# A change to a kernel

A Trainium2 kernel in raw Bass. Each change is traced through the code before it is run; then its result is given, and at the end why.

## The inputs

From the reference program:

~~~python
kernel_name = 'mk_xattn_ffn_d1_seqx_r4_6c2756'
~~~

The reference program's inputs, by name, type and shape:

~~~text
x: float32 [8, 256, 256]
ctx_1024: float32 [8, 256, 256]
L0_xattn_wq: float32 [256, 256]
L0_xattn_bq: float32 [256]
L0_xattn_wk: float32 [256, 256]
L0_xattn_bk: float32 [256]
L0_xattn_wv: float32 [256, 256]
L0_xattn_bv: float32 [256]
L0_ffn_wqkv: float32 [2, 256, 1536]
L0_ffn_q_scale: float32 [2, 64]
L0_ffn_k_scale: float32 [2, 64]
L0_ffn_wo: float32 [2, 512, 256]
L0_ffn_ln_g: float32 [2, 256]
L0_ffn_ln_b: float32 [2, 256]
L0_ffn_w1: float32 [2, 256, 1364]
L0_ffn_b1: float32 [2, 1364]
L0_ffn_w2: float32 [2, 682, 256]
L0_ffn_b2: float32 [2, 256]
~~~

## The kernel

This version passes the check below. Parts that the changes do not touch are left out, as marked.

~~~python
import math
from collections import namedtuple
from contextlib import ExitStack
import concourse.mybir as mybir
import numpy as np
ALU = mybir.AluOpType
ACT = mybir.ActivationFunctionType
F32 = mybir.dt.float32
F32R = mybir.dt.float32r
BF16 = mybir.dt.bfloat16
AX_X = mybir.AxisListType.X
P = 128
B, N, D = 8, 256, 256
T = N // P
KD = D // P
XH, XD = 16, D // 16
LAYERS = 2
H, HD = 8, 64
INNER = H * HD
HP = INNER // P
WINDOW = 128
HID = int(D * 4 * 2 / 3)
J = -(-HID // P)
HID_LAST = HID - (J - 1) * P
WHOLE = (J - 1) * P
HALF = P // 2
LAST = slice(HALF, HALF + HID_LAST)
VW = 32
MASKED = 1e30
BIGGEST = 3e38
GAP = 2
PAIRS_OF_TILES = 3
SLOTS = 4
X_SLOTS = 8
COLUMNS = (1, 0, 2)
EPS = 1e-5
NORM_FLOOR = 1e-12
# ... lines 38 to 60 left out
def in_slots(b):
    return np.broadcast_to(np.asarray(b).reshape(XH // 4, 4, 1, XD), (XH // 4, 4, VW // XD, XD)).reshape(XH // 4, P).T
def laid_out(inputs):
    arrays = {short: np.ascontiguousarray(inputs[name]) for short, name in INPUTS} | constants()
    columns = [in_slots(inputs["L0_xattn_bk"]), in_slots(inputs["L0_xattn_bq"]), arrays.pop("c_low"), arrays.pop("c_picks")]
    arrays["ctx"] = np.ascontiguousarray(np.swapaxes(arrays["ctx"], 1, 2))
    arrays["columns"] = np.ascontiguousarray(np.concatenate(columns, 1))
    return arrays
class Count:
    def __init__(self, sem, keys, by=1):
        self.sem, self.by = sem, by
        self.number = {key: i + 1 for i, key in enumerate(keys)}
    def of(self, *key):
        return self.sem, self.number.get(key, 0) * self.by
Kept = namedtuple("Kept", "ident mhalf floor eps unread zero_row yn table b1 b2 ln mask wqkv wo w1 w2 ident_in y_in table_ready small_in weights_in high low set_up base")
PIECES = ("k", "q", "v", "wo", "w1", "w2")
JOBS = LAYERS * B
def kept_tiles(nc, ctx):
    def sb(name, shape, dt):
        return ctx.enter_context(nc.sbuf_tensor("r_" + name, shape, dt))
    def sem(name):
        return ctx.enter_context(nc.semaphore("r_" + name))
    ident = sb("ident", [P, P], F32)
# ... lines 84 to 87 left out
    zero_row = sb("zero_row", [1, P], F32)
    yn = sb("yn", [P, 2, T, D], F32)
    table = sb("table", [P, LAYERS, 2, 2, T, HD], F32)
    b1 = sb("b1", [P, LAYERS, 2, J], F32)
    b2 = sb("b2", [P, LAYERS, D], F32)
    ln = sb("ln", [P, LAYERS, 2, KD], F32)
    mask = sb("mask", [P, PAIRS_OF_TILES * P], F32)
    def weights(name, shape):
        both = [sb(name + s, shape, F32R) for s in ("hi", "lo")]
        landing = nc.alloc_sbuf_tensor_at("r_" + name + "_landing", shape, F32, offset=nc.sbuf_base - 4 * shape[1] * shape[2])
        return both + [landing]
# ... lines 99 to 107 left out
def parts_of(kept, piece):
    if piece in "kqv":
        c = COLUMNS["kqv".index(piece)]
        return [[w[:, :, c * INNER:(c + 1) * INNER]] for w in kept.wqkv]
    if piece == "wo":
        return [[w[:, :, :]] for w in kept.wo]
    if piece == "w1":
        return [[w[:, :, 0:2 * WHOLE + HID_LAST], w[:, :, 2 * WHOLE + HALF:2 * WHOLE + HALF + HID_LAST]] for w in kept.w1]
    return [[w[:, 0:J - 1], w[0:HID_LAST, J - 1]] for w in kept.w2]
def fetch(engine, io, kept, piece, l):
    if piece in "kqv":
        c = COLUMNS["kqv".index(piece)]
        sources = [io["wqkv"][l].rearrange("(k p) n -> p k n", p=P)[:, :, c * INNER:(c + 1) * INNER]]
    elif piece == "wo":
        sources = [io[piece][l].rearrange("(k p) n -> p k n", p=P)]
    elif piece == "w1":
        source, landing = io["w1"][l].rearrange("(k p) n -> p k n", p=P), kept.w1[2]
        for c in range(2):
            engine.dma_start(landing[:, :, c * WHOLE:(c + 1) * WHOLE],
                             source[:, :, c * HID:c * HID + WHOLE]).then_inc(kept.weights_in["w1"].sem, 16)
            engine.dma_start(landing[:, :, 2 * WHOLE + c * HALF:2 * WHOLE + c * HALF + HID_LAST],
                             source[:, :, c * HID + WHOLE:(c + 1) * HID]).then_inc(kept.weights_in["w1"].sem, 16)
        return
    else:
        sources = [io["w2"][l, 0:(J - 1) * P].rearrange("(k p) n -> p k n", p=P), io["w2"][l, (J - 1) * P:HID]]
    for to, source in zip(parts_of(kept, piece)[2], sources):
        engine.dma_start(to, source).then_inc(kept.weights_in[piece].sem, 16)
def take_high(act, kept, piece, l):
    act.wait_ge(*kept.weights_in[piece].of(l))
    for to, _, landed in zip(*parts_of(kept, piece)):
        done = act.activation(to, landed, ACT.Copy)
    done.then_inc(kept.high[piece].sem, 1)
def take_low(pool, kept, piece, l):
    pool.wait_ge(*kept.high[piece].of(l))
    for taken, to, landed in zip(*parts_of(kept, piece)):
        done = pool.tensor_tensor(to, landed, taken.bitcast(F32), ALU.subtract)
    done.then_inc(kept.low[piece].sem, 1)
def load_vectors(sp, io, kept, turns, scale):
# ... lines 146 to 150 left out
    for l in range(LAYERS):
        for c, name in enumerate(("k_scale", "q_scale")):
            src = io[name][l]
            sp.dma_start(scale[:, l, c, 0], src.partition_broadcast(P)).then_inc(done, 16)
            sp.dma_start(scale[:, l, c, 1, 0:half], src[half:HD].partition_broadcast(P)).then_inc(done, 16)
            sp.dma_start(scale[:, l, c, 1, half:HD], src[0:half].partition_broadcast(P)).then_inc(done, 16)
        for c in range(2):
            src = io["b1"][l][c * HID:(c + 1) * HID]
# ... lines 159 to 161 left out
            sp.dma_start(kept.b1[LAST, l, c, J - 1:J], src[m:HID].rearrange("(p j) -> p j", j=1),
                         allow_slow_non_contiguous=True).then_inc(done, 16)
        sp.dma_start(kept.b2[:, l], io["b2"][l].partition_broadcast(P)).then_inc(done, 16)
        for c, name in enumerate(("ln_g", "ln_b")):
            sp.dma_start(kept.ln[:, l, c], io[name][l].rearrange("(k p) -> p k", p=P),
                         allow_slow_non_contiguous=True).then_inc(done, 16)
VECTORS = 5 + LAYERS * 13
CROSS = {
# ... lines 170 to 183 left out
LAYER = {
# ... lines 185 to 218 left out
SEAM = {'PE': (197, 1, 3), 'ACT': (102, 1, 1, 1, 1), 'DVE': (150, 1, 3), 'POOL': (46, 1, 1)}
def samples(engine):
    listed = [(stage, k + ahead, g) for k in range(-3, B + 2) for stage, ahead, g in CROSS[engine] if 0 <= k + ahead < B]
    if engine == "PE":
        listed.remove(("keys", 0, 0))
        listed.insert(listed.index(("turn_x", 0, 0)), ("keys", 0, 0))
    if engine == "DVE":
        listed.insert(listed.index(("low_x", 0, 0)), ("low_ctx", 0, 0))
    if engine == "POOL":
        listed.remove(("low_ctx", 0, 0))
    return listed
def jobs(engine):
    first = [("clear", 0, 0)] if engine == "POOL" else []
    return first + [(stage, k + ahead, g) for k in range(-4, JOBS + 4) for stage, ahead, g in LAYER[engine] if 0 <= k + ahead < JOBS]
def merged(engine):
    of = [[(0,) + item for item in (samples(engine) if engine in CROSS else [])], [(1,) + item for item in jobs(engine)]]
    listed = []
    for i, n in enumerate(SEAM.get(engine, ())):
        listed += of[i % 2][:n]
        del of[i % 2][:n]
    return listed + of[0] + of[1]
CROSS_RINGS = {"other": (0, 1, 2, 3, 4, 5, 6), "scores": (0, 1, 2, 3, 4, 5, 6), "sums": (7,)}
PER_MAX = 2
def cross_units(stage, s, g):
    if stage in ("keys", "queries", "values", "turn_x", "turn_max", "turn_out"):
        return [("other", (stage, s, g))]
    if stage == "max":
        return [("other", (stage, s, h)) for h in range(PER_MAX * g, PER_MAX * (g + 1))]
    if stage == "scores":
        return [("scores", (stage, s, h)) for h in range(4 * g, 4 * g + 4)]
    return [("sums", (stage, s, g // 2))] if stage == "sum" and g % 2 == 0 else []
LAYER_RINGS = dict.fromkeys(("turn_y", "project", "turn_qk", "scores", "turn_probs", "values", "output", "turn_h", "hidden"), (0, 1, 2, 3, 4, 5, 6)) | {"down": (7,)}
def layer_units(stage, j, g):
    if stage in ("turn_y", "project", "turn_qk", "turn_probs", "turn_h", "hidden"):
        return [(stage, (stage, j, g))]
    if stage == "scores":
        return [(stage, (stage, j, 2 * g)), (stage, (stage, j, 2 * g + 1))]
    if stage == "values" and g % 2 == 0:
        return [(stage, (stage, j, g // 2))]
    return [(stage, (stage, j, 0))] if stage in ("output", "down") and g == 0 else []
# ... lines 259 to 262 left out
        occupant, turn = {}, {}
# ... lines 264 to 272 left out
    def tile(self, phase, unit):
        return self.psum[self.units[phase, unit][0]]
    def wait_emptied(self, pe, phase, unit):
        occupied = self.units[phase, unit][1]
        if occupied:
            of, (stage, n, g) = occupied
            pe.wait_ge(*self.readers[of][stage](n, g))
def cross_attention(nc, io, dram, kept, banks, ctx):
    GROUPS = XH // 4
    def did(order, stage):
        return [(s, g) for name, s, g in samples(order) if name == stage]
    def heads(order, stage, count):
        return [(s, h) for s, g in did(order, stage) for h in range(count * g, count * (g + 1))]
    def sb(name, shape, dt):
        return ctx.enter_context(nc.sbuf_tensor("x_" + name, shape, dt))
    def sem(name):
        return ctx.enter_context(nc.semaphore("x_" + name))
    def count(name, keys, by=1):
        return Count(sem(name), keys, by)
    ident, ident_in = kept.ident, kept.ident_in
# ... lines 293 to 312 left out
    x1 = sb("x1", [P, 2, T, D], F32)
# ... lines 314 to 321 left out
    stats = sb("stats", [P, 2, 2, T, 6], F32)
    mv = sb("mv", [P, 2, 2, T, 2], F32)
# ... lines 324 to 326 left out
    rstd = sb("rstd", [P, 2, 2, T], F32)
# ... lines 328 to 340 left out
    x_in, xres_in, c_in, x1_out, y_out = [[count(f"{name}{b}", [(s,) for s in everyone if s % 2 == b], 16) for b in range(2)]
                                          for name in ("x_in", "xres_in", "c_in", "x1_out", "y_out")]
# ... lines 343 to 366 left out
    def bank(*unit):
        return banks.tile(0, unit)
    def full(*unit):
        return filled[banks.units[0, unit][0]].of(*unit)
    def fills(*unit):
        return filled[banks.units[0, unit][0]].sem
    def wait_for(engine, signal):
        if signal[1] > 0:
            engine.wait_ge(*signal)
    def wait_emptied(pe, *unit):
        banks.wait_emptied(pe, 0, unit)
    def ctx_split(s):
        return (lo_ctx_first, 1) if s == 0 else lo_ctx.of(s, 0)
    last = B - 1
# ... lines 381 to 387 left out
    def sync(sp):
        def load_x(s):
            if s < B:
                wait_for(sp, norm_ready[0].of(s - 2, 0))
                sp.dma_start(xin[:, s % 2], io["x"][s].rearrange("(t p) d -> p t d", p=P)).then_inc(x_in[s % 2].sem, 16)
        def load_ctx(s):
            if s < B:
                if s >= 2:
                    sp.wait_ge(*ctx_split(s - 2))
                sp.dma_start(cin[:, s % 2], io["ctx"][s].rearrange("(k p) n -> p k n", p=P)).then_inc(c_in[s % 2].sem, 16)
        def load_residual(s):
            if s < B:
                wait_for(sp, x1_ready.of(s - 2, T - 1))
                sp.dma_start(xres[:, s % 2], io["x"][s].rearrange("(t p) d -> p t d", p=P)).then_inc(xres_in[s % 2].sem, 16)
        def store(s):
            sp.wait_ge(*x1_ready.of(s, T - 1))
            sp.dma_start(dram["x1"][s].rearrange("(t p) d -> p t d", p=P), x1[:, s % 2]).then_inc(x1_out[s % 2].sem, 16)
            sp.wait_ge(*norm_ready[1].of(s, 0))
            sp.dma_start(dram["y"][s].rearrange("(t p) d -> p t d", p=P), y[:, s % 2]).then_inc(y_out[s % 2].sem, 16)
        load_x(0)
        sp.dma_start(ident[:, :], io["c_ident"]).then_inc(ident_in, 16)
        load_ctx(0)
        sp.dma_start(columns[:, :], io["columns"]).then_inc(columns_in, 16)
# ... lines 411 to 417 left out
        for s in everyone:
# ... lines 419 to 426 left out
            if s == B - 2:
                sp.wait_ge(kept.table_ready, 1)
                for b in range(2):
                    sp.wait_ge(*y_out[b].of(b))
                    sp.dma_start(kept.yn[:, b], dram["y"][b].rearrange("(t p) d -> p t d", p=P)).then_inc(kept.y_in[b].sem, 16)
            if s > 0:
                store(s - 1)
        store(B - 1)
    def tensor(pe):
        pe.wait_ge(ident_in, 16)
        def turn_in(s, kind, src):
            wait_emptied(pe, kind, s, 0)
            for d in range(KD):
                for t in range(T):
                    mm = pe.transpose(bank(kind, s, 0)[:, d * N + t * P:d * N + (t + 1) * P],
                                      src[:, s % 2, t, d * P:(d + 1) * P], ident[:, :])
            mm.then_inc(fills(kind, s, 0), 1)
        def project(s, g, kind, c):
            wait_emptied(pe, kind, s, g)
            for half in range(2):
                of = slice(4 * (2 * g + half), 4 * (2 * g + half) + 4)
                for i, (at, z) in enumerate(((hi, 0), (hi, 1), (lo, 0))):
                    for d in range(KD):
                        w = wslot[z][:, c, d, of].rearrange("p h s r -> p (h s r)")
                        mm = pe.matmul(bank(kind, s, g)[:, half * N:(half + 1) * N], w, at[:, s % 2, c, d],
                                       start=(i == 0 and d == 0), stop=(i == 2 and d == KD - 1))
            mm.then_inc(fills(kind, s, g), 1)
# ... lines 454 to 547 left out
    def scalar(act):
        def load_weights(c):
            act.dma_start(wraw[:, c], io[("wk", "wq", "wv")[c]].rearrange("(k p) n -> p k n", p=P)).then_inc(weights_in[c], 16)
        def high_weights(c):
            act.wait_ge(weights_in[c], 16)
            for s in range(2):
                done = act.activation(wslot[0][:, c, :, :, s], wraw[:, c].rearrange("p k (h r) -> p k h r", r=XD), ACT.Copy)
            done.then_inc(whi_ready, 1)
# ... lines 556 to 561 left out
        def step(stage, s, g):
            b = s % 2
            if stage in ("high_ctx", "high_x"):
                i, done = (0, hi_ctx) if stage == "high_ctx" else (1, hi_x)
                if s >= 2:
                    if i == 0:
                        act.wait_ge(*full("keys", s - 2, 1))
                        act.wait_ge(*full("values", s - 2, 0))
                    else:
                        act.wait_ge(*full("queries", s - 2, 1))
                act.wait_ge(*(c_in[b].of(s) if i == 0 else full("turn_x", s, 0)))
                act.activation(hi[:, b, i], cin[:, b] if i == 0 else bank("turn_x", s, 0)[:, :].rearrange("p (k t) -> p k t", k=KD),
                               ACT.Copy).then_inc(done.sem, 1)
                if s == 0 and i == 0:
                    high_weights(1)
                    act.wait_ge(weights_in[2], 16)
                    act.activation(wv[0][:, :, :], wraw[:, 2], ACT.Copy).then_inc(whi_ready, 1)
                    act.wait_ge(columns_in, 16)
                    act.activation(sel[:, :, :], picks.unsqueeze(2).to_broadcast([P, XH, P]), ACT.Copy).then_inc(sel_cast, 1)
                    act.wait_ge(low_ready, 1)
            if stage == "high_k":
                if s >= 2:
                    act.wait_ge(*full("scores", s - 2, 8 * g + 7))
                act.wait_ge(*full("keys", s, g))
                for half in range(2):
                    c = 2 * g + half
                    done = act.activation(khi[:, b, c], bank("keys", s, g)[:, half * N:(half + 1) * N], ACT.Identity,
                                          bias=bias[:, 0, c:c + 1])
                done.then_inc(k_high.sem, 1)
            if stage == "high_q":
                wait_for(act, q_low.of(s - 1, g))
                act.wait_ge(*full("queries", s, g))
                for half in range(2):
                    c = 2 * g + half
                    done = act.activation(qlow[:, c], bank("queries", s, g)[:, half * N:(half + 1) * N], ACT.Identity,
                                          scale=low[:, 0:1], bias=low_bias[:, c:c + 1])
                done.then_inc(q_high.sem, 1)
            if stage == "low_max":
                wait_for(act, mrow_ready.of(s - 1, 0))
                act.wait_ge(*full("turn_max", s, 0))
                act.activation(mlow[:, :], bank("turn_max", s, 0)[:, 0:N], ACT.Copy, scale=low[:, 0:1]).then_inc(mlow_ready.sem, 1)
            if stage == "exp":
                wait_for(act, probs_used.of(s, g - 2) if g >= 2 else probs_used.of(s - 1, g + 2))
                for h in range(4 * g, 4 * g + 4):
                    act.wait_ge(*full("scores", s, h))
                    act.activation(probs[:, h % X_SLOTS, :], bank("scores", s, h)[:, :],
                                   ACT.Exp, scale=XD ** -0.5).then_inc(probs_ready.sem, 1)
            if stage == "copy_out":
                if s == 0 and g == 0:
                    act.wait_ge(wlo_ready, 3)
                if s >= 2:
                    act.wait_ge(*full("turn_out", s - 2, 1))
                act.wait_ge(*probs_used.of(s, 2 * g + 1))
                act.activation(oT[:, b, 2 * g:2 * g + 2], bank("sum", s, g)[:, :].rearrange("p (g t) -> p g t", g=2),
                               ACT.Copy).then_inc(oT_ready.sem, 1)
                if g == 1 and 0 < s <= len(PIECES):
                    take_high(act, kept, PIECES[s - 1], 0)
        return step
    def gpsimd(pool):
# ... lines 621 to 623 left out
        pool.memset(kept.eps[:, :], EPS).then_inc(kept.set_up, 1)
        pool.memset(kept.zero_row[:, :], 0.0).then_inc(kept.set_up, 1)
        pool.memset(eps[:, :], EPS).then_inc(set_up, 1)
        pool.memset(zeros[:, :], 0.0).then_inc(set_up, 1)
# ... lines 628 to 633 left out
        def root(s, i):
            b = s % 2
            pool.wait_ge(*var_ready[i].of(s, 0))
            pool.tensor_tensor(veps[:, b, i], mv[:, b, i, :, 1], eps[:, :], ALU.add).then_inc(eps_added[i].sem, 1)
            pool.wait_ge(*eps_added[i].of(s, 0))
            pool.tensor_tensor(rstd[:, b, i], veps[:, b, i], mhalf[:, :], ALU.pow).then_inc(rstd_ready[i].sem, 1)
        def normalise(s, i, src, dst):
            b = s % 2
            pool.tensor_tensor(dst[:, b], src[:, b], mv[:, b, i, :, 0].unsqueeze(2).to_broadcast([P, T, D]),
                               ALU.subtract).then_inc(centred[i].sem, 1)
            pool.wait_ge(*centred[i].of(s, 0))
            pool.wait_ge(*rstd_ready[i].of(s, 0))
            pool.tensor_tensor(dst[:, b], dst[:, b], rstd[:, b, i].unsqueeze(2).to_broadcast([P, T, D]),
                               ALU.mult).then_inc(norm_ready[i].sem, 1)
        def step(stage, s, g):
            b = s % 2
            if stage == "norm_in":
                root(s, 0)
                if s >= 2:
                    pool.wait_ge(*full("turn_x", s - 2, 0))
                normalise(s, 0, xin, xn)
            if stage == "low_ctx":
                pool.wait_ge(*hi_ctx.of(s, 0))
                pool.tensor_tensor(lo[:, b, 0], cin[:, b], hi[:, b, 0].bitcast(F32), ALU.subtract).then_inc(lo_ctx.sem, 1)
            if stage == "spread":
                if s >= 1:
                    pool.wait_ge(*full("turn_max", s - 1, 0))
                pool.wait_ge(*max_ready.of(s, XH - 1))
                pool.tensor_tensor(nm8[:, :, :, :], nm[:, b].unsqueeze(2).to_broadcast([P, T, 8, XH]),
                                   zeros[:, :].unsqueeze(1).unsqueeze(1).to_broadcast([P, T, 8, XH]),
                                   ALU.add).then_inc(spread.sem, 1)
            if stage == "residual":
                pool.wait_ge(*xres_in[b].of(s))
                pool.wait_ge(*att_ready.of(s, g))
                pool.tensor_tensor(x1[:, b, g], x1[:, b, g], xres[:, b, g], ALU.add).then_inc(x1_ready.sem, 1)
            if stage == "norm_out":
                root(s, 1)
                wait_for(pool, y_out[b].of(s - 2))
                normalise(s, 1, x1, y)
                if s == 0:
                    pool.wait_ge(kept.small_in, 16 * VECTORS)
                    for l in range(LAYERS):
                        for c in range(2):
                            for i in range(2):
                                last = pool.tensor_tensor(kept.table[:, l, c, i], turns[:, c, i],
                                                          scale[:, l, c, i].unsqueeze(1).to_broadcast([P, T, HD]), ALU.mult)
                    last.then_inc(kept.table_ready, 1)
                if 0 < s <= len(PIECES):
                    take_low(pool, kept, PIECES[s - 1], 0)
        return step
    def vector(dve):
        def low_weights(c):
            dve.wait_ge(whi_ready, c + 1)
            for s in range(2):
                done = dve.tensor_tensor(wslot[1][:, c, :, :, s], wraw[:, c].rearrange("p k (h r) -> p k h r", r=XD),
                                         wslot[0][:, c, :, :, s].bitcast(F32), ALU.subtract)
            done.then_inc(wlo_ready, 1)
        dve.wait_ge(set_up, 5)
        def statistics(s, i, src):
            b = s % 2
            for t in range(T):
                done = dve.bn_stats(stats[:, b, i, t], src[:, b, t])
            done.then_inc(stats_ready[i].sem, 1)
            dve.wait_ge(*stats_ready[i].of(s, 0))
            dve.tensor_copy(carrier[:, :], stats[:, b, i, :, 0])
            for t in range(T):
                done = dve.bn_aggr(mv[:, b, i, t], stats[:, b, i, t])
            done.then_inc(var_ready[i].sem, 1)
        def low_half(s, g, kind, c, high, to):
            for half in range(2):
                i = 2 * g + half
                done = dve.scalar_tensor_tensor(to[:, s % 2, i], bank(kind, s, g)[:, half * N:(half + 1) * N],
                                                bias[:, c, i:i + 1], high[:, i].bitcast(F32), ALU.add, ALU.subtract)
            return done
# ... lines 708 to 771 left out
    return {"SP": sync, "PE": tensor, "ACT": scalar, "POOL": gpsimd, "DVE": vector}, freed
def layers(nc, io, dram, out, kept, banks, freed, ctx):
    def did(order, *stages):
        return [(j, g) for name, j, g in jobs(order) if name in stages]
    TURNS = ((1, 0), (0, 0), (1, 1), (0, 1))
    at = {"next": kept.base}
    def sb(name, shape, dt):
        offset = at["next"]
        at["next"] += -(-4 * math.prod(shape[1:]) // 32) * 32
        return nc.alloc_sbuf_tensor_at("l_" + name, shape, dt, offset=offset)
    def sem(name):
        return ctx.enter_context(nc.semaphore("l_" + name))
    def count(name, keys, by=1):
        return Count(sem(name), keys, by)
    def of_half(name, done, by):
        return [count(f"{name}{b}", [(j,) for j in done if j % 2 == b], by) for b in range(2)]
    ident, yn, table, b1, b2, ln, mask = kept.ident, kept.yn, kept.table, kept.b1, kept.b2, kept.ln, kept.mask
    wqkv, wo, w1, w2 = kept.wqkv, kept.wo, kept.w1, kept.w2
    mhalf, floor, eps, unread, zero_row = kept.mhalf, kept.floor, kept.eps, kept.unread, kept.zero_row
    yT = [sb("yT" + s, [P, 2, 2 * (N + GAP)], F32R) for s in ("hi", "lo")]
    ssq = sb("ssq", [P, 2, T, 2, H], F32)
# ... lines 793 to 796 left out
    qk = sb("qk", [P, 2, 4, HP, N], F32R)
    probs = sb("probs", [P, H, PAIRS_OF_TILES * P], F32)
    nm = sb("nm", [P, 2, H, T], F32)
    total = sb("total", [P, 2, H, T], F32)
    share = sb("share", [P, 2, H, T], F32)
    stats = sb("stats", [P, 2, T, 6], F32)
    mv = sb("mv", [P, 2, T, 2], F32)
    veps = sb("veps", [P, 2, T], F32)
    carrier = sb("carrier", [P, T], F32)
    rstd = sb("rstd", [P, 2, T], F32)
    probsT = sb("probsT", [P, SLOTS, PAIRS_OF_TILES * P], F32)
    y1 = sb("y1", [P, 2, T, D], F32)
    h = sb("h", [P, 2, T, D], F32)
    x1 = sb("x1", [P, T, D], F32)
    zT = [sb("zT" + s, [P, 2, KD, N], F32R) for s in ("hi", "lo")]
    gate = sb("gate", [P, 2, N], F32)
    u = [sb("u" + s, [P, J, N], F32R) for s in ("hi", "lo")]
    uf = sb("uf", [P, 2, N], F32)
    q, k = [[qk[:, :, 2 * i + s] for s in range(2)] for i in range(2)]
    cleared, taken = sem("cleared"), sem("taken")
    filled = {i: count(f"filled{i}", keys) for i, keys in banks.filled_by[1].items()}
    yT_hi, yT_lo = count("yT_hi", did("ACT", "high_y")), count("yT_lo", did("DVE", "low_y"))
    sq_ready, ssq_sum = count("sq_ready", did("ACT", "square")), count("ssq_sum", did("DVE", "sum_squares"))
    floored, terms_ready = count("floored", did("DVE", "floor")), count("terms_ready", did("DVE", "rotate"))
    swapped, norm_ready = count("swapped", did("DVE", "rotate")), count("norm_ready", did("POOL", "power"))
# ... lines 822 to 838 left out
    out_ready = count("out_ready", [key for key in did("POOL", "add_x1") if key[0] >= B])
    shifted, y_out = of_half("shifted", range(JOBS), 5 * 16), of_half("y_out", range(B), 16)
# ... lines 841 to 849 left out
    def bank(*unit):
        return banks.tile(1, unit)
    def full(*unit):
        return filled[banks.units[1, unit][0]].of(*unit)
    def fills(*unit):
        return filled[banks.units[1, unit][0]].sem
    def wait_for(engine, signal):
        if signal[1] > 0:
            engine.wait_ge(*signal)
    def wait_emptied(pe, *unit):
        banks.wait_emptied(pe, 1, unit)
    def wait_freed(engine, what):
        for signal in freed[what]:
            engine.wait_ge(*signal)
    def halves(tile, b):
        return tile[:, b].rearrange("p (d c) -> p d c", d=2)[:, :, 0:N]
    def scaled(j):
        return bank("turn_h", j, 0)[:, :].rearrange("p (d t) -> p d t", d=KD)
    products = ((0, 0), (0, 1), (1, 0))
    def sync(sp):
        def step(stage, j, _):
            l, b = j // B, j % 2
            if stage == "load_y" and j >= 2:
                sp.wait_ge(*y1_ready.of(j - 2, 0))
                if l > 0:
                    sp.wait_ge(*y_out[b].of(j - B))
                sp.dma_start(yn[:, b], dram["y"][j].rearrange("(t p) d -> p t d", p=P)).then_inc(kept.y_in[b].sem, 16)
            if stage == "shift":
                if j == 0:
                    wait_freed(sp, "all")
                sp.wait_ge(*y1_ready.of(j, 0))
                if j >= 2:
                    sp.wait_ge(*(y_out[b].of(j - 2) if j - 2 < B else out_ready.of(j - 2, 0)))
                s = shifted[b].sem
                sp.dma_start(h[:, b, :, 0:P], y1[:, b, :, 0:P]).then_inc(s, 16)
                sp.dma_start(h[1:113, b, :, P:D], y1[0:112, b, :, P:D]).then_inc(s, 16)
                sp.dma_start(h[113:P, b, :, P:D], y1[112:P - 1, b, :, P:D]).then_inc(s, 16)
                sp.dma_start(h[0:1, b, 1, P:D], y1[P - 1:P, b, 0, P:D]).then_inc(s, 16)
                sp.dma_start(h[0:1, b, 0, P:D], zero_row[:, :]).then_inc(s, 16)
            if stage == "fetch_wo" and j == B - 1:
                sp.wait_ge(*y1_ready.of(j, 0))
                fetch(sp, io, kept, "wo", 1)
            if stage == "fetch_w2" and j == B - 1:
                sp.wait_ge(*y2_ready.of(j, 0))
                fetch(sp, io, kept, "w2", 1)
            if stage == "load_x1" and l > 0:
                wait_for(sp, out_out.of(j - 1))
                sp.dma_start(x1[:, :, :], dram["x1"][j - B].rearrange("(t p) d -> p t d", p=P)).then_inc(x1_in.sem, 16)
            if stage == "store_y" and l == 0:
                sp.wait_ge(*y2_ready.of(j, 0))
                sp.dma_start(dram["y"][B + j].rearrange("(t p) d -> p t d", p=P), h[:, b]).then_inc(y_out[b].sem, 16)
            if stage == "store_out" and l > 0:
                sp.wait_ge(*out_ready.of(j, 0))
                sp.dma_start(out[j - B].rearrange("(t p) d -> p t d", p=P), x1[:, :, :]).then_inc(out_out.sem, 16)
        return step
    def tensor(pe):
        def turn(kind, j, src):
            wait_emptied(pe, kind, j, 0)
            for d in range(KD):
                for t in range(T):
                    mm = pe.transpose(bank(kind, j, 0)[:, d * N + t * P:d * N + (t + 1) * P],
                                      src[:, j % 2, t, d * P:(d + 1) * P], ident[:, :])
            mm.then_inc(fills(kind, j, 0), 1)
        def step(stage, j, g):
            l, b = j // B, j % 2
            if stage == "turn_y":
                pe.wait_ge(*kept.y_in[b].of(j))
                turn("turn_y", j, yn)
            if stage == "project":
                t, c = g // 3, g % 3
                if g == 0:
                    if j == 0:
                        pe.wait_ge(cleared, 2)
                    pe.wait_ge(*yT_lo.of(j, 0))
                if t == 0 and j % B == 0:
                    pe.wait_ge(*kept.low["kqv"[c]].of(l))
                wait_emptied(pe, "project", j, g)
                for e, (x, w) in enumerate(products):
                    for d in range(KD):
                        at = t * P + (0 if d == 0 else N + GAP - 1)
                        mm = pe.matmul(bank("project", j, g)[:, :], yT[x][:, b, at:at + P],
                                       wqkv[w][:, d, COLUMNS[c] * INNER:(COLUMNS[c] + 1) * INNER],
                                       start=(e == 0 and d == 0), stop=(e == 2 and d == KD - 1))
                mm.then_inc(fills("project", j, g), 1)
            if stage == "turn_qk":
                c, half = TURNS[g]
                if half == 0:
                    pe.wait_ge(*(k_ready.of(j, T - 1) if c == 0 else q_sum.of(j, T - 1)))
                wait_emptied(pe, "turn_qk", j, g)
                for pr in range(2):
# ... lines 940 to 981 left out
                    if j % B == 0:
                        pe.wait_ge(*kept.low["wo"].of(l))
                    pe.wait_ge(*o_lo.of(j, 1))
                    wait_emptied(pe, "output", j, 0)
                for e, (x, w) in enumerate(products):
                    for p in range(HP):
                        mm = pe.matmul(bank("output", j, 0)[:, g * D:(g + 1) * D], k[x][:, b, p, g * P:(g + 1) * P], wo[w][:, p, :],
                                       start=(e == 0 and p == 0), stop=(e == 2 and p == HP - 1))
                if g == T - 1:
                    mm.then_inc(fills("output", j, 0), 1)
            if stage == "turn_h":
                pe.wait_ge(*h_ready.of(j, 0))
                turn("turn_h", j, h)
            if stage == "hidden":
                if g == 0:
                    if j % B == 0:
                        pe.wait_ge(*kept.low["w1"].of(l))
                    pe.wait_ge(*z_lo.of(j, 0))
                wait_emptied(pe, "hidden", j, g)
                for a in range(2 if g < J - 1 else 1):
                    for e, (w, x) in enumerate(products):
                        for d in range(KD):
                            c = a * WHOLE + g * P if g < J - 1 else 2 * WHOLE
                            mm = pe.matmul(bank("hidden", j, g)[:, a * N:(a + 1) * N], w1[w][:, d, c:c + P], zT[x][:, b, d],
                                           start=(e == 0 and d == 0), stop=(e == 2 and d == KD - 1))
                mm.then_inc(fills("hidden", j, g), 1)
            if stage == "down":
                if g == 0:
                    if j % B == 0:
                        pe.wait_ge(*kept.low["w2"].of(l))
                    wait_emptied(pe, "down", j, 0)
                pe.wait_ge(*u_lo.of(j, g))
                for t in range(T):
                    for e, (x, w) in enumerate(products):
                        mm = pe.matmul(bank("down", j, 0)[:, t * D:(t + 1) * D], u[x][:, g, t * P:(t + 1) * P], w2[w][:, g, :],
                                       start=(e == 0 and g == 0 and t == 0), stop=(e == 2 and g == J - 1), skip_group_check=True)
                mm.then_inc(u_used.sem if g < J - 1 else fills("down", j, 0), 1)
        return step
    def scalar(act):
        act.wait_ge(kept.set_up, 4)
        def step(stage, j, g):
            l, b = j // B, j % 2
            if stage == "high_y":
                if j == 0:
                    wait_freed(act, "queries")
                if j >= 2:
                    act.wait_ge(*full("project", j - 2, 5))
                act.wait_ge(*full("turn_y", j, 0))
                act.activation(halves(yT[0], b), bank("turn_y", j, 0)[:, :].rearrange("p (d t) -> p d t", d=KD),
                               ACT.Copy).then_inc(yT_hi.sem, 1)
            if stage == "square":
# ... lines 1033 to 1035 left out
                act.wait_ge(*full("project", j, 3 * t + c))
                wait_for(act, ssq_sum.of(j, g - 2) if g >= 2 else ssq_sum.of(j - 1, g + 2))
                act.activation(sq[:, c], bank("project", j, 3 * t + c)[:, :], ACT.Square).then_inc(sq_ready.sem, 1)
            if stage == "copy_v":
# ... lines 1040 to 1065 left out
            if stage == "exp":
# ... lines 1067 to 1069 left out
                for t in range(T):
                    at = slice(t * P, t * P + (t + 1) * P)
                    last = act.activation(probs[:, g, at], probs[:, g, at], ACT.Exp, scale=-1.0,
                                          bias=nm[:, b, g, t:t + 1], accum_out=total[:, b, g, t:t + 1])
                last.then_inc(exp_ready.sem, 1)
            if stage == "copy_turned":
                if j == 0 and g == 0:
                    wait_freed(act, "all")
                act.wait_ge(*full("turn_probs", j, g))
                wait_for(act, probsT_used.of(j, g // 2 - 2) if g >= 4 else probsT_used.of(j - 1, g // 2 + 2))
                act.activation(probsT[:, g % SLOTS, :], bank("turn_probs", j, g)[:, 0:PAIRS_OF_TILES * P],
                               ACT.Copy).then_inc(probsT_ready.sem, 1)
# ... lines 1082 to 1088 left out
            if stage == "gelu":
                rows, at = (slice(0, P), slice(N, 2 * N)) if g < J - 1 else (LAST, slice(0, N))
                act.wait_ge(*full("hidden", j, g))
                wait_for(act, uf_ready.of(j, g - 2) if g >= 2 else uf_ready.of(j - 1, g + J - 2))
                act.activation(gate[rows, g % 2], bank("hidden", j, g)[rows, at], ACT.Gelu,
                               bias=b1[rows, l, 1, g:g + 1]).then_inc(gate_ready.sem, 1)
            if stage == "high_u":
                r = P if g < J - 1 else HID_LAST
                if j >= 1:
                    act.wait_ge(*(u_used.of(j - 1, g) if g < J - 1 else full("down", j - 1, 0)))
                act.wait_ge(*uf_ready.of(j, g))
                act.activation(u[0][0:r, g], uf[0:r, g % 2], ACT.Copy).then_inc(u_hi.sem, 1)
        return step
    def gpsimd(pool):
        pool.wait_ge(kept.set_up, 4)
        def step(stage, j, g):
            l, b = j // B, j % 2
            if stage == "clear":
                wait_freed(pool, "queries")
                for i in range(2):
                    pool.memset(yT[i][:, :, N + GAP - 1:N + GAP].bitcast(F32), 0.0).then_inc(cleared, 1)
            if stage == "power":
                t, c = g // 2, g % 2
                pool.wait_ge(*floored.of(j, g))
                pool.tensor_tensor(rnorm[:, b, t, c], ssq[:, b, t, c], mhalf[:, :], ALU.pow).then_inc(norm_ready.sem, 1)
            if stage == "add_q":
                m = 4 * b + 2 * g + 1
                pool.wait_ge(*terms_ready.of(j, 2 * g + 1))
                pool.tensor_tensor(rot[:, m], rot[:, m], rot[:, 9], ALU.add).then_inc(q_sum.sem, 1)
            if stage == "scale_k":
                slot = rot[:, 4 * b + 2 * g].rearrange("p (h d) -> p h d", d=HD)
                pool.wait_ge(*norm_ready.of(j, 2 * g))
                pool.wait_ge(*k_sum.of(j, g))
                pool.tensor_tensor(slot, slot, rnorm[:, b, g, 0].unsqueeze(2).to_broadcast([P, H, HD]),
                                   ALU.mult).then_inc(k_ready.sem, 1)
            if stage == "divide":
                pool.wait_ge(*share_ready.of(j, g))
                for t in range(T):
                    p = probs[:, g, t * P:t * P + (t + 1) * P]
                    last = pool.tensor_tensor(p, p, share[:, b, g, t:t + 1].to_broadcast([P, (t + 1) * P]), ALU.mult)
                last.then_inc(probs_ready.sem, 1)
            if stage == "root":
                pool.wait_ge(*var_ready.of(j, 0))
                pool.tensor_tensor(veps[:, b], mv[:, b, :, 1], eps[:, :], ALU.add).then_inc(eps_added.sem, 1)
                pool.wait_ge(*eps_added.of(j, 0))
                pool.tensor_tensor(rstd[:, b], veps[:, b], mhalf[:, 0:T], ALU.pow).then_inc(rstd_ready.sem, 1)
            if stage == "add_bias":
                if j == 0:
                    wait_freed(pool, "all")
                    for i in range(2):
                        pool.memset(u[i][:, J - 1].bitcast(F32), 0.0).then_inc(cleared, 1)
                pool.wait_ge(*full("turn_h", j, 0))
                for t in range(T):
                    last = pool.tensor_tensor(h[:, b, t], y1[:, b, t], b2[:, l], ALU.add)
                last.then_inc(y1b_ready.sem, 1)
            if stage == "low_u":
                r = P if g < J - 1 else HID_LAST
                pool.wait_ge(*u_hi.of(j, g))
                pool.tensor_tensor(u[1][0:r, g], uf[0:r, g % 2], u[0][0:r, g].bitcast(F32), ALU.subtract).then_inc(u_lo.sem, 1)
            if stage == "add_x1" and l > 0:
                pool.wait_ge(*x1_in.of(j))
                pool.wait_ge(*y2_ready.of(j, 0))
                for t in range(T):
                    last = pool.tensor_tensor(x1[:, t], h[:, b, t], x1[:, t], ALU.add)
                last.then_inc(out_ready.sem, 1)
            if stage == "new_low" and j == B - 1:
                take_low(pool, kept, PIECES[g], 1)
        return step
    def vector(dve):
        dve.wait_ge(kept.set_up, 4)
        def step(stage, j, g):
            l, b = j // B, j % 2
            t, c = g // 2, g % 2
            if stage == "low_y":
                if j == 0:
                    wait_freed(dve, "queries")
                dve.wait_ge(*yT_hi.of(j, 0))
                dve.tensor_tensor(halves(yT[1], b), bank("turn_y", j, 0)[:, :].rearrange("p (d t) -> p d t", d=KD),
                                  halves(yT[0], b).bitcast(F32), ALU.subtract).then_inc(yT_lo.sem, 1)
            if stage == "sum_squares":
                dve.wait_ge(*sq_ready.of(j, g))
                dve.tensor_reduce(ssq[:, b, t, c], sq[:, c].rearrange("p (h d) -> p h d", d=HD),
                                  AX_X, ALU.add).then_inc(ssq_sum.sem, 1)
            if stage == "rotate":
                src = bank("project", j, 3 * t + c)[:, :].rearrange("p (h d) -> p h d", d=HD)
# ... lines 1174 to 1177 left out
                if j > 0 or t > 0:
                    dve.wait_ge(*(k_sum, q_sum)[c].of(*((j, 0) if t > 0 else (j - 1, 1))))
                dve.tensor_tensor(second[:, :, 0:half], src[:, :, half:HD],
                                  table[:, l, c, 1, t, 0:half].unsqueeze(1).to_broadcast([P, H, half]), ALU.mult)
# ... lines 1182 to 1191 left out
            if stage == "add_k":
                m = 4 * b + 2 * g
                dve.wait_ge(*terms_ready.of(j, 2 * g))
                dve.tensor_tensor(rot[:, m], bank("project", j, 3 * g)[:, :], rot[:, 8], ALU.add).then_inc(k_sum.sem, 1)
            if stage == "low_qk":
                if g == 0 and j < 2:
# ... lines 1198 to 1203 left out
            if stage == "max":
# ... lines 1205 to 1212 left out
                for t in range(T):
                    at = slice(t * P, t * P + (t + 1) * P)
                    last = dve.tensor_tensor_reduce(probs[:, g, at], bank("scores", j, g)[:, at], mask[:, at],
                                                    rnorm[:, b, t, 1, g:g + 1], BIGGEST, ALU.add, ALU.min, nm[:, b, g, t:t + 1])
                last.then_inc(max_ready.sem, 1)
            if stage == "invert":
                dve.wait_ge(*exp_ready.of(j, g))
# ... lines 1220 to 1222 left out
                dve.tensor_tensor(k[1][:, b, 2 * g:2 * g + 2], bank("values", j, g)[:, :].rearrange("p (r t) -> p r t", r=2),
                                  k[0][:, b, 2 * g:2 * g + 2].bitcast(F32), ALU.subtract).then_inc(o_lo.sem, 1)
            if stage == "add_y":
                if j == 0:
                    wait_freed(dve, "all")
                wait_for(dve, y1b_ready.of(j - 2, 0))
                dve.wait_ge(*full("output", j, 0))
                dve.tensor_tensor(y1[:, b], bank("output", j, 0)[:, :].rearrange("p (t d) -> p t d", t=T), yn[:, b],
                                  ALU.add).then_inc(y1_ready.sem, 1)
            if stage == "stats":
                dve.wait_ge(*shifted[b].of(j))
                for t in range(T):
                    last = dve.bn_stats(stats[:, b, t], h[:, b, t])
                last.then_inc(stats_ready.sem, 1)
                dve.wait_ge(*stats_ready.of(j, 0))
                dve.reciprocal(carrier[:, :], stats[:, b, :, 0])
                for t in range(T):
                    last = dve.bn_aggr(mv[:, b, t], stats[:, b, t])
                last.then_inc(var_ready.sem, 1)
            if stage == "norm":
                dve.wait_ge(*rstd_ready.of(j, 0))
                for t in range(T):
                    last = dve.tensor_scalar(h[:, b, t], h[:, b, t], mv[:, b, t, 0:1], rstd[:, b, t:t + 1],
                                             ALU.subtract, ALU.mult)
                last.then_inc(h_ready.sem, 1)
            if stage == "scale_z":
                dve.wait_ge(*full("turn_h", j, 0))
                for d in range(KD):
                    last = dve.tensor_scalar(scaled(j)[:, d], scaled(j)[:, d],
                                             ln[:, l, 0, d:d + 1], ln[:, l, 1, d:d + 1], ALU.mult, ALU.add)
                last.then_inc(z_ready.sem, 1)
            if stage == "low_z":
                dve.wait_ge(*z_hi.of(j, 0))
                dve.tensor_tensor(zT[1][:, b], scaled(j), zT[0][:, b].bitcast(F32), ALU.subtract).then_inc(z_lo.sem, 1)
            if stage == "gate_up":
                r, rows = (P, slice(0, P)) if g < J - 1 else (HID_LAST, LAST)
                dve.wait_ge(*gate_ready.of(j, g))
                wait_for(dve, u_lo.of(j, g - 2) if g >= 2 else u_lo.of(j - 1, g + J - 2))
                dve.scalar_tensor_tensor(uf[0:r, g % 2], bank("hidden", j, g)[0:r, 0:N], b1[rows, l, 0, g:g + 1],
                                         gate[rows, g % 2], ALU.add, ALU.mult).then_inc(uf_ready.sem, 1)
            if stage == "add_down":
                dve.wait_ge(*full("down", j, 0))
                dve.wait_ge(*y1b_ready.of(j, 0))
                dve.tensor_tensor(h[:, b], bank("down", j, 0)[:, :].rearrange("p (t d) -> p t d", t=T), h[:, b],
                                  ALU.add).then_inc(y2_ready.sem, 1)
        return step
    stored = [y_out[b].of(B - 2 + b) for b in range(2)] + [out_out.of(JOBS - 1)]
    return {"SP": sync, "PE": tensor, "ACT": scalar, "POOL": gpsimd, "DVE": vector, "stored": stored}
INPUTS = (("x", "x"), ("ctx", "ctx_1024"), ("wq", "L0_xattn_wq"), ("wk", "L0_xattn_wk"),
          ("wv", "L0_xattn_wv"), ("bv", "L0_xattn_bv"), ("wqkv", "L0_ffn_wqkv"),
          ("q_scale", "L0_ffn_q_scale"), ("k_scale", "L0_ffn_k_scale"), ("wo", "L0_ffn_wo"),
          ("ln_g", "L0_ffn_ln_g"), ("ln_b", "L0_ffn_ln_b"), ("w1", "L0_ffn_w1"), ("b1", "L0_ffn_b1"),
          ("w2", "L0_ffn_w2"), ("b2", "L0_ffn_b2"))
def build(nc, io, out):
    dram = {
        "x1": nc.dram_tensor("x1", (B, N, D), F32).ap(),
        "y": nc.dram_tensor("y", ((LAYERS + 1) * B, N, D), F32).ap(),
    }
    with ExitStack() as ctx:
        kept = kept_tiles(nc, ctx)
        banks = Banks([ctx.enter_context(nc.psum_tensor(f"ps{i}", [P, 512], F32)) for i in range(8)])
        cross, freed = cross_attention(nc, io, dram, kept, banks, ctx)
        layer = layers(nc, io, dram, out, kept, banks, freed, ctx)
        def both(name, engine):
            steps = cross[name](engine), layer[name](engine)
            for phase, stage, n, g in merged(name):
                steps[phase](stage, n, g)
        block = ctx.enter_context(nc.Block())
        @block.sync
        def _(sp):
            both("SP", sp)
            for done in layer["stored"]:
                sp.wait_ge(*done)
        @block.tensor
        def _(pe):
            both("PE", pe)
        @block.scalar
        def _(act):
            both("ACT", act)
        @block.gpsimd
        def _(pool):
            both("POOL", pool)
        @block.vector
        def _(dve):
            both("DVE", dve)
def kernel(**inputs):
    import concourse.bacc as bacc
    from concourse.bass_utils import run_bass_kernel_spmd
    nc = bacc.Bacc("TRN2", target_bir_lowering=False, num_devices=1)
    arrays = laid_out(inputs)
    io = {k: nc.dram_tensor("in_" + k, a.shape, mybir.dt.from_np(a.dtype), kind="ExternalInput").ap()
          for k, a in arrays.items()}
    out = nc.dram_tensor("out_dram", (B, N, D), F32, kind="ExternalOutput").ap()
    build(nc, io, out)
    r = run_bass_kernel_spmd(nc, [{"in_" + k: a for k, a in arrays.items()}], core_ids=[0])
    return r.results[0]["out_dram"]
~~~

## The check

Each version is built for the chip and then run in the instruction-level simulator with its race detector on. The run must end, and the outputs must be finite and agree with the reference within bounds. A version can fail by a data race, a semaphore race, a deadlock, NaN or inf, wrong values, a read of memory that it has not written, or a refusal by the build. The simulator fills memory that was never written with NaN and refuses most reads of bytes that still belong to an earlier tile.

## Change 1, to the kernel above

~~~diff
--- before.py
+++ after.py
@@ -806,7 +806,7 @@
     rstd = sb("rstd", [P, 2, T], F32)
     probsT = sb("probsT", [P, SLOTS, PAIRS_OF_TILES * P], F32)
     y1 = sb("y1", [P, 2, T, D], F32)
-    h = sb("h", [P, 2, T, D], F32)
+    h = sb("h", [P, 3, T, D], F32)
     x1 = sb("x1", [P, T, D], F32)
     zT = [sb("zT" + s, [P, 2, KD, N], F32R) for s in ("hi", "lo")]
     gate = sb("gate", [P, 2, N], F32)
@@ -877,15 +877,15 @@
             if stage == "shift":
                 if j == 0:
                     wait_freed(sp, "all")
+                if j >= 3:
+                    sp.wait_ge(*(y_out[1 - b].of(j - 3) if j - 3 < B else out_ready.of(j - 3, 0)))
+                s, c = shifted[b].sem, j % 3
+                sp.dma_start(h[0:1, c, 0, P:D], zero_row[:, :]).then_inc(s, 16)
                 sp.wait_ge(*y1_ready.of(j, 0))
-                if j >= 2:
-                    sp.wait_ge(*(y_out[b].of(j - 2) if j - 2 < B else out_ready.of(j - 2, 0)))
-                s = shifted[b].sem
-                sp.dma_start(h[:, b, :, 0:P], y1[:, b, :, 0:P]).then_inc(s, 16)
-                sp.dma_start(h[1:113, b, :, P:D], y1[0:112, b, :, P:D]).then_inc(s, 16)
-                sp.dma_start(h[113:P, b, :, P:D], y1[112:P - 1, b, :, P:D]).then_inc(s, 16)
-                sp.dma_start(h[0:1, b, 1, P:D], y1[P - 1:P, b, 0, P:D]).then_inc(s, 16)
-                sp.dma_start(h[0:1, b, 0, P:D], zero_row[:, :]).then_inc(s, 16)
+                sp.dma_start(h[1:113, c, :, P:D], y1[0:112, b, :, P:D]).then_inc(s, 16)
+                sp.dma_start(h[113:P, c, :, P:D], y1[112:P - 1, b, :, P:D]).then_inc(s, 16)
+                sp.dma_start(h[:, c, :, 0:P], y1[:, b, :, 0:P]).then_inc(s, 16)
+                sp.dma_start(h[0:1, c, 1, P:D], y1[P - 1:P, b, 0, P:D]).then_inc(s, 16)
             if stage == "fetch_wo" and j == B - 1:
                 sp.wait_ge(*y1_ready.of(j, 0))
                 fetch(sp, io, kept, "wo", 1)
@@ -897,7 +897,7 @@
                 sp.dma_start(x1[:, :, :], dram["x1"][j - B].rearrange("(t p) d -> p t d", p=P)).then_inc(x1_in.sem, 16)
             if stage == "store_y" and l == 0:
                 sp.wait_ge(*y2_ready.of(j, 0))
-                sp.dma_start(dram["y"][B + j].rearrange("(t p) d -> p t d", p=P), h[:, b]).then_inc(y_out[b].sem, 16)
+                sp.dma_start(dram["y"][B + j].rearrange("(t p) d -> p t d", p=P), h[:, j % 3]).then_inc(y_out[b].sem, 16)
             if stage == "store_out" and l > 0:
                 sp.wait_ge(*out_ready.of(j, 0))
                 sp.dma_start(out[j - B].rearrange("(t p) d -> p t d", p=P), x1[:, :, :]).then_inc(out_out.sem, 16)
@@ -1139,7 +1139,7 @@
                         pool.memset(u[i][:, J - 1].bitcast(F32), 0.0).then_inc(cleared, 1)
                 pool.wait_ge(*full("turn_h", j, 0))
                 for t in range(T):
-                    last = pool.tensor_tensor(h[:, b, t], y1[:, b, t], b2[:, l], ALU.add)
+                    last = pool.tensor_tensor(h[:, j % 3, t], y1[:, b, t], b2[:, l], ALU.add)
                 last.then_inc(y1b_ready.sem, 1)
             if stage == "low_u":
                 r = P if g < J - 1 else HID_LAST
@@ -1149,7 +1149,7 @@
                 pool.wait_ge(*x1_in.of(j))
                 pool.wait_ge(*y2_ready.of(j, 0))
                 for t in range(T):
-                    last = pool.tensor_tensor(x1[:, t], h[:, b, t], x1[:, t], ALU.add)
+                    last = pool.tensor_tensor(x1[:, t], h[:, j % 3, t], x1[:, t], ALU.add)
                 last.then_inc(out_ready.sem, 1)
             if stage == "new_low" and j == B - 1:
                 take_low(pool, kept, PIECES[g], 1)
@@ -1232,7 +1232,7 @@
             if stage == "stats":
                 dve.wait_ge(*shifted[b].of(j))
                 for t in range(T):
-                    last = dve.bn_stats(stats[:, b, t], h[:, b, t])
+                    last = dve.bn_stats(stats[:, b, t], h[:, j % 3, t])
                 last.then_inc(stats_ready.sem, 1)
                 dve.wait_ge(*stats_ready.of(j, 0))
                 dve.reciprocal(carrier[:, :], stats[:, b, :, 0])
@@ -1242,7 +1242,7 @@
             if stage == "norm":
                 dve.wait_ge(*rstd_ready.of(j, 0))
                 for t in range(T):
-                    last = dve.tensor_scalar(h[:, b, t], h[:, b, t], mv[:, b, t, 0:1], rstd[:, b, t:t + 1],
+                    last = dve.tensor_scalar(h[:, j % 3, t], h[:, j % 3, t], mv[:, b, t, 0:1], rstd[:, b, t:t + 1],
                                              ALU.subtract, ALU.mult)
                 last.then_inc(h_ready.sem, 1)
             if stage == "scale_z":
@@ -1263,7 +1263,7 @@
             if stage == "add_down":
                 dve.wait_ge(*full("down", j, 0))
                 dve.wait_ge(*y1b_ready.of(j, 0))
-                dve.tensor_tensor(h[:, b], bank("down", j, 0)[:, :].rearrange("p (t d) -> p t d", t=T), h[:, b],
+                dve.tensor_tensor(h[:, j % 3], bank("down", j, 0)[:, :].rearrange("p (t d) -> p t d", t=T), h[:, j % 3],
                                   ALU.add).then_inc(y2_ready.sem, 1)
         return step
     stored = [y_out[b].of(B - 2 + b) for b in range(2)] + [out_out.of(JOBS - 1)]
~~~

### Trace

1. The hunks, in order.
 - `h` grows from `[P, 2, T, D]` to `[P, 3, T, D]`, which adds T*D*4 = 2048 bytes per partition.
 - `shift`: the slot becomes `c = j % 3`. The reuse wait moves to job j-3, before `y1_ready`. The zero-row DMA goes first, and the other four DMAs follow `y1_ready`. All still increment `shifted[b]`.
 - `store_y` reads `h[:, j % 3]`.
 - `add_bias` writes `h[:, j % 3, t]` on POOL.
 - `add_x1` reads `h[:, j % 3, t]` on POOL.
 - `stats` reads `h[:, j % 3, t]` on DVE.
 - `norm` reads and writes `h[:, j % 3, t]` on DVE.
 - `add_down` reads and writes `h[:, j % 3]` on DVE.

2. Space. The tensors after `h` move up by 2048 bytes, since `sb` in `layers` allocates from `at["next"]`. The start `kept.base` and some allocations are left out, so the total cannot be formed. Growth is small. Moving the tensors also changes which cross-attention bytes they overlie. The printed guards are `wait_freed(..., "queries")` for the early tiles and `wait_freed(..., "all")` for the later users. `rnorm`, `rot` and the contents of `freed` are left out. `ssq` and `yT` lie before `h` or have unchanged order, so their addresses stay put where they precede `h`. After it come `x1`, `zT`, `gate`, `u` and `uf`, all used after the first `shift` or `add_y`, which wait for "all". `x1` is first filled in layer 1. No fault appears in the printed lines.

3. `shift` for the first trips. j=0 has c=0, b=0; j=1 has c=1, b=1; neither waits for an older slot. j=2 has c=2, b=0; slot 2 has no former user, so no wait is needed.
 At j=3, c=0 and b=1, so `y_out[1 - b]` is `y_out[0]` and `.of(0)` is 16: the store of job 0 has read slot 0. At j=10, job 7 gives `y_out[1].of(7)` = 64, and 1-b with b=0 is 1, which matches. At j=11, job 8 is not below B, so `out_ready.of(8, 0)` is used; `add_x1` for job 8 is the final reader through the indexed stages. At j=15, `out_ready.of(12, 0)` guards slot 0. The parity of j-3 is opposite to j's, so every count exists.

4. Do the five DMAs still cover slot c? Columns 0:P come from one copy on all partitions. Columns P:D come from rows 1:113 and 113:P, with row 0 for t=1 from `y1[P - 1:P, b, 0, P:D]` and row 0 for t=0 from `zero_row`. The destinations are disjoint, so their order is immaterial. The five increments total 80 = 5*16, the step of `shifted`. The Trainium skill's DMA page says that completion is not FIFO per issuing engine, but the consumer asks for the full sum.

5. Can the early zero-row DMA meet another job's wait on `shifted[b]`? Jobs 1 and 3 share `shifted[1]`. Job 3's zero DMA can add 16 once job 0 is stored and SP has passed earlier waits. SP's `shift` of job 2 has waited for `y1_ready.of(2, 0)`, from DVE's `add_y`. If DVE performs `stats` of job 1 before `add_y` of job 2, then `dve.wait_ge(*shifted[b].of(1))` is already past. The table that fixes this is in the omitted `LAYER`. The question remains conditional, with no certain fault.

6. DVE and POOL users of `h`. For j=2, `stats` reads slot 2 after `shifted[0]` reaches 160, and `norm` rewrites slot 2 in place and increments `h_ready`. `add_bias` writes slot 2 after `full("turn_h", 2, 0)`. `add_down` reads slot 2 after `y1b_ready`. `store_y` reads slot 2 after `y2_ready`. These agree among themselves. The widened index is in the free dimension, so operand partitions, dtype and shape stay legal.

7. Which use of `h` lies outside the diff? PE's stage is `pe.wait_ge(*h_ready.of(j, 0))` followed by `turn("turn_h", j, h)`. The helper `turn` reads `src[:, j % 2, t, d * P:(d + 1) * P]`. It is shared with `turn_y`, whose `yn` still has two slots, and no hunk touches it. By job, as written slot against read slot:
 - j=0: 0 and 0.
 - j=1: 1 and 1.
 - j=2: 2 and 0.
 - j=3: 0 and 1.
 - j=4: 1 and 0.
 - j=5: 2 and 1.
 - j=6: 0 and 0; j=7: 1 and 1; then the pattern repeats.
 - j=15: 0 and 1.
 Slot 2 is never read by PE.

8. Follow j=2. Slot 0 was last normally owned by job 0, whose `add_down` left `h` as the layer output of sample 0. PE transposes that, rather than the normalised sample 2, into the `turn_h` bank. `scale_z` applies `ln` to it, `low_z` and the high half form `zT`, and `hidden` and `down` multiply it. `add_down` adds the result to the correct residual in slot 2. The residual survives, but the FFN contribution comes from another sample and is not normalised. The bytes are written and finite, so neither NaN nor an unwritten read follows. Sample 2's layer-0 output in `dram["y"]` is wrong, and layer 1 reads it. If job 3 has already overwritten part of slot 0, the operand is still not sample 2.

9. Does the misread also create a race? `turn_h` of job 2 reads slot 0, and job 3's `shift` writes slot 0. Its four later DMAs wait for `y1_ready.of(3, 0)`, reached through `output` of job 3 on PE. The zero DMA waits only for `y_out[0].of(0)` plus whatever SP did before it. If SP's list places `store_y` of job 2 before `shift` of job 3, `y2_ready.of(2, 0)` orders it, because `y2_ready` follows `down`, which follows `turn_h`. Otherwise nothing shown orders a row-0 write with PE's read. Job 3 reading slot 1 against `shift` of job 4 is the same question. So is job 4 reading slot 0 against `add_down` of job 3. The answers lie in the omitted `LAYER` lists.

10. Deadlock: the new wait for job j-3 is weaker than the former wait for j-2, and both precede nothing that feeds them. Moving it ahead of `y1_ready` adds no cycle, since job j-3's store does not depend on `shift` of j.

11. Weighing. The wrong slot in `turn` holds on every schedule from job 2 on, in 10 of 16 jobs, and replaces the FFN input completely. A race between PE's misread and a neighbouring job's write is a serious alternative; it would be reported before outputs are compared, but it rests on unseen stage order. The forecast is finite, wrong values, with a data race as the second possibility.

Verdict before the run: it gives wrong values (chance of passing: 2 in 100).

### Result

The version failed with a data race.

~~~text
RaceCondition: Single-core race (core 0)
READ(l_h_72) without proper synchronization with prior op WRITE(l_h_72) that updates l_shifted0 to 416, but this READ only waited on l_shifted0 >= 400. The prior op is SDMA packets on HWDGE queue of SP (qSPDynamicHW) engines 0,1,2,3,4,5,6,7,8,9,10,11,12,13,14,15 (#159 on engine 0).
Prior Instruction I-330 :  SP DMACopy wait:S[l_y_out1]>=64 out=[dt.float32@l_h_72_set+640:[[1536, 1], [8, 16], [1, 8]]] in=[dt.float32@r_zero_row_set:[[128, 1], [8, 16], [1, 8]]] queue=qSPDynamicHW mode=Copy oob_is_err=True cce_op=AluOpType.bypass single_packet=False ant_dge_precooked=False  update:S[l_shifted0]+=16
Current Instruction I-6709 :  PE Matmult out=[dt.float32@ps6_set+256:[[512, 128], [1, 128]]] in=[dt.float32@r_ident_set:[[128, 128], [1, 128]], dt.float32@l_h_72_set+640:[[1536, 128], [1, 128]]] start_tensor_calc=True stop_tensor_calc=True is_transpose=True tile_size=(128, 128) tile_position=(0, 0) 
~~~

## Trying a fix

Steps 7 and 9 found this fault. The PE read at `l_h_72_set+640` is job 9 in slot 1; the SP write is job 10's zero row, taking `l_shifted0` from 400 to 416. A repair must make `turn` index `h` by `j % 3`, while `yn` keeps two slots.

~~~diff
--- before.py
+++ after.py
@@ -909,5 +909,5 @@
                 for t in range(T):
                     mm = pe.transpose(bank(kind, j, 0)[:, d * N + t * P:d * N + (t + 1) * P],
-                                      src[:, j % 2, t, d * P:(d + 1) * P], ident[:, :])
+                                      src[:, j % (3 if kind == "turn_h" else 2), t, d * P:(d + 1) * P], ident[:, :])
             mm.then_inc(fills(kind, j, 0), 1)
         def step(stage, j, g):
~~~

Job 9 then transposes slot 0, whose five DMAs `stats` awaited, while job 10 fills slot 1. Reuse by job j+3 waits for the store or `out_ready` of job j, which follow `turn_h`. No space or count changes. The remaining risk is the early increment of `shifted[b]` against the `stats` wait of job j-2: likely DVE runs that before `add_y` of job j-1, so a pass is expected. Chance of passing: 89 in 100.

The patched version passed the check.

The pass confirms that PE's slot choice was the fault, and the patch cures it: it adds no wait and keeps the three slots and the early zero-row DMA. It gives up nothing of the change. The forecast's DVE order, `stats` of job j-2 before `add_y` of job j-1, was a guess at the left-out `LAYER`; the run reported nothing against it, though the patched version was not run on a chip.

## Why change 1 failed

The deciding rule comes from the message: a write and a read of the same bytes need an order between them. The slot arithmetic comes from the code. Before the change, `shift` of job j+1 used the other slot from `turn_h` of job j, and job j+2's DMAs into the same slot waited for job j's store or `out_ready`. A chip would be harmed too, because the changed code makes PE transpose another job's slot in 10 of 16 jobs.

The trace in hindsight. Step 7 found the cause, and the count of 10 jobs that step 11 takes from it is right. Step 9 rightly saw that the zero-row DMA can meet PE's misread, but it tried only the pairs around jobs 2 to 4 and left them to stage order. The error lies in step 11, which ranked wrong values above the race, although it noted that a race is reported before outputs are compared.

Step 9 never carried the pair into layer 1. There `if stage == "store_y" and l == 0:` no longer makes SP wait for `y2_ready`, and the early DMA `sp.dma_start(h[0:1, c, 0, P:D], zero_row[:, :])` has only the wait on job j-3 as its own slot wait. The order of SP's other waits is set in the omitted `LAYER`.

Step 5 left open whether job 3's early increment can meet job 1's wait on `shifted[1]`. The patched version keeps those lines, and its run reported nothing there.

To carry over. When a buffer's slot count changes, follow each helper that indexes it through a parameter. If one reader keeps the old modulus, test its read against every write that another job makes to that slot, wherever in the schedule the waits differ, before forecasting wrong values, since this check reports the race first.
